# A change to a kernel

A Trainium2 kernel in raw Bass. Each change is traced through the code before it is run; then its result is given, and at the end why.

## The kernel

This version passes the check below. Parts that the changes do not touch are left out, as marked.

~~~python
import concourse.bass as bass
from concourse import mybir
from contextlib import ExitStack
def flamingo_layer(nc, x_in, ctx_in, g_xattn, g_ffn, WqT, bq, WkT, bk, WvT, bv, WoT, bo,
                   gate_w, gate_z, gate_s, up_w, up_z, up_s, down_w, down_z, down_s, out):
    fp32, fp16, bf16, i32 = mybir.dt.float32, mybir.dt.float16, mybir.dt.bfloat16, mybir.dt.int32
    ALU, ACT, AX = mybir.AluOpType, mybir.ActivationFunctionType, mybir.AxisListType
    P = 128
    B, C, T = x_in.shape
    HEADS, WIN = 8, 16
    HD = C // HEADS
    PAD = WIN // 2
    QB = 32
    KW = QB + WIN
    KP = 64
    NJ = T // QB
    HG = 4
    GC = HG * HD
    NQ = 4
    JQ = NJ // NQ
    G = NQ * 2
# ... lines 22 to 25 left out
    NK = T // P
    SC = 2
    NC = F // (P * SC)
    ROWS = B * C
    TB = 1024
    NT = ROWS // TB
    TT = TB // P
    NQT = NT * SC
    QU = 3 * NK
    NU = NQT * QU
    QG = 2 * NK
# ... lines 37 to 43 stand in the diff
    ND = 2 * SC
    NPC = NGU + ND
    ctx = ExitStack()
    with ctx:
        def sb(name, shape, dt, stack=ctx):
            return stack.enter_context(nc.sbuf_tensor(name, shape, dt))
        def sem(name):
            return ctx.enter_context(nc.semaphore(name))
        xT = sb("xT", [P, B, 2, NK, P], fp16)
        ident = sb("ident", [P, P], fp32)
# ... lines 54 to 59 stand in the diff
        att = ExitStack()
        CW = PAD + T + 24
        xt = sb("xt", [P, T], fp32, att)
        ct = sb("ct", [P, CW], fp32, att)
        nat = sb("nat", [P, T], fp32, att)
        k_hl = sb("k_hl", [P, 2, T], fp16, att)
        q_hl = sb("q_hl", [P, 2, T], fp16, att)
        vn = sb("vn", [P, 9, C], fp32, att)
        vn_hl = sb("vn_hl", [P, 9, 2, C], fp16, att)
# ... lines 69 to 96 stand in the diff
        on = sb("on", [P, 2, NJ, HD], fp32, att)
        oT = sb("oT", [P, 2, HALF], fp32, att)
        rows = sb("rows", [P, 2, T], fp32, att)
        att.close()
        raw_w = sb("raw_w", [P, 2, KH, P], i32)
# ... lines 102 to 108 stand in the diff
        d_part = sb("d_part", [P, 2, TB], fp32)
        oacc = sb("oacc", [P, NCT, NT, TB], fp32)
        row_dram = nc.dram_tensor("rows_after_attention", (B, P, T), fp32, kind="Internal").ap()
        pair = [ctx.enter_context(nc.psum_tensor(f"bank{n}", [P, 2, HALF], fp32)) for n in range(4)]
        bank = [pair[n // 2][:, n % 2, :] for n in range(8)]
        proj = bank[0:2]
        score = bank[2:4]
        turned = [ctx_t[:, :].bitcast(fp16) for ctx_t in bank[4:6]]
        mixed = bank[6:8]
        consts_loaded, gates_loaded, wo_loaded = sem("consts_loaded"), sem("gates_loaded"), sem("wo_loaded")
# ... lines 119 to 123 left out
        row_loaded, residual_set, row_kept = sem("row_loaded"), sem("residual_set"), sem("row_kept")
# ... lines 125 to 131 left out
        scores_ready, max_ready, shifted, probs_ready, sum_ready, folded = (
            sem("scores_ready"), sem("max_ready"), sem("shifted"), sem("probs_ready"), sem("sum_ready"),
            sem("folded"))
        probs_turned, pT_ready, pv_ready = sem("probs_turned"), sem("pT_ready"), sem("pv_ready")
        picked = sem("picked")
        rinv_ready, o_scaled, oT_ready, attended = (
            sem("rinv_ready"), sem("o_scaled"), sem("oT_ready"), sem("attended"))
        stats2_done, mv2_done, rstd2_done, row_normed = (
            sem("stats2_done"), sem("mv2_done"), sem("rstd2_done"), sem("row_normed"))
        hi_ready, lo_ready, vn_zeroed = sem("hi_ready"), sem("lo_ready"), sem("vn_zeroed")
# ... lines 142 to 144 left out
        unit_ready, acc_started, summed, silu_ready, hid_ready, h_hi_ready, h_lo_ready = (
            sem("unit_ready"), sem("acc_started"), sem("summed"), sem("silu_ready"), sem("hid_ready"),
# ... lines 147 to 150 left out
        out_turned, out_ready = sem("out_turned"), sem("out_ready")
        stored, oacc_zeroed = sem("stored"), sem("oacc_zeroed")
        N_CONST = 7
        def batches(eng, batch):
            batch(0, 0, 0, 2)
            batch(1, 1, 1, 2)
            with eng.Fori(1, B // 2 - 1) as i:
                batch(2 * i, 0, 2, 2)
                batch(2 * i + 1, 1, 2, 2)
# ... lines 160 to 165 stand in the diff
            return [(b - 1, G + g - n)] if prev else []
        def quarter(u):
            q = u // QU
            return q, q // SC, q % SC, u % QU // 3, u % 3
        def down_unit(c, u):
            x = u // 3 - LAG
            return None if isinstance(c, int) and NQT * NK * c + x < 0 else x
        def count(c, x, mine):
            own = [r for r in range(NK) if ((r + LAG) % NK in D_DVE) == mine]
            return c * NQT * len(own) + x // NK * len(own) + sum(r <= x % NK for r in own)
        def by_dve(x):
            return (x + LAG) % NK in D_DVE
        def down_emptied(c, x):
            return (d_summed if by_dve(x) else d_scaled), count(c, x, by_dve(x))
        def emptied(c, u):
            before = u - 4
            while True:
                cc, v = (c - 1, before + NU) if before < 0 else (c, before)
                if isinstance(cc, int) and cc < 0:
                    return None
                q, t, i, k, m = quarter(v)
                if m < 2 and k == 0:
                    return acc_started, (cc * NQT + q) * 2 + m + 1
                if m < 2:
                    return summed, (cc * NQT + q) * QS + 2 * k + m - 1
                if down_unit(cc, v) is not None:
                    return down_emptied(cc, down_unit(cc, v))
                before -= 4
        def due(c, u, late, last):
# ... lines 195 to 197 left out
            if j < ND:
                return [(c, NGU + j)]
            return [] if last else [(c + 1, j - ND)]
        left = [("down", x) for x in range(NQT * NK - LAG, NQT * NK)]
# ... lines 202 to 205 left out
        def end_emptied(n):
            if n < 4:
                return emptied(NC - 1, NU + n)
# ... lines 209 to 222 left out
        def _(sp):
            sp.dma_start(xt[:, :], x_in[0]).then_inc(x_loaded, 16)
            sp.dma_start(ct[:, PAD:PAD + T], ctx_in[0]).then_inc(ctx_loaded, 16)
# ... lines 226 to 233 left out
            for m, v in enumerate((gate_s, up_s)):
                sp.dma_start(gu_stage[m * NK:(m + 1) * NK, 0:F], v).then_inc(s_loaded, 16)
# ... lines 236 to 241 left out
            def load_ctx(b):
                used, = first_wait(sp, 3 * b)
                sp.wait_ge(v_proj, used)
                sp.dma_start(ct[:, PAD:PAD + T], ctx_in[bass.ds(b, 1)].rearrange("a c t -> (a c) t"))\
                  .then_inc(ctx_loaded, 16)
            def move_k(b, par):
                ready, used = first_wait(sp, b + 1, G * (b - 1))
# ... lines 249 to 251 left out
                for hg in range(2):
                    for copy in range(2):
                        sp.dma_start(ks[GC * copy:GC * copy + GC, par, hg, :, PAD:PAD + T],
                                     k_hl[GC * hg:GC * hg + GC, :, :]).then_inc(k_moved, 16)
            def move_q(b):
# ... lines 257 to 260 left out
                for hg in range(2):
                    for part in range(2):
                        sp.dma_start(qs[GC * part:GC * part + GC, hg, :],
                                     q_hl[GC * hg:GC * hg + GC, part, :]).then_inc(q_moved, 16)
            def place_v(b, par):
                ready, used = first_wait(sp, b + 1, G * (b - 1))
# ... lines 267 to 269 left out
                for d in (0, KP):
                    for dst, src in (
                            (vt[d + PAD:d + KW, par, 0], vn_hl[PAD:KW, 0]),
                            (vt[d:d + KW, par, 4:NJ:4], vn_hl[0:KW, 1:8]),
                            (vt[d:d + KW, par, 1:NJ:4], vn_hl[QB:QB + KW, 0:8]),
                            (vt[d:d + KW, par, 2:NJ:4], vn_hl[2 * QB:2 * QB + KW, 0:8]),
                            (vt[d:d + QB, par, 3:NJ:4], vn_hl[3 * QB:P, 0:8]),
                            (vt[d + QB:d + KW, par, 3:NJ - 1:4], vn_hl[0:WIN, 1:8]),
                            (vt[d + QB:d + QB + PAD, par, NJ - 1], vn_hl[0:PAD, 8])):
                        sp.dma_start(dst, src).then_inc(v_placed, 16)
            def load_row(b, par):
                kept, used = first_wait(sp, 16 * (b - 1), b - 1)
                if not isinstance(b, int) or b > 1:
                    sp.wait_ge(row_kept, kept)
                    sp.wait_ge(row_normed, used)
                sp.dma_start(rows[:, par, :], x_in[bass.ds(b, 1)].rearrange("a c t -> (a c) t"))\
                  .then_inc(row_loaded, 16)
            def keep_row(b, par):
                done, = first_wait(sp, 2 * b + 2)
                sp.wait_ge(attended, done)
                sp.dma_start(row_dram[bass.ds(b, 1)].rearrange("a p n -> (a p) n"), rows[:, par, :])\
                  .then_inc(row_kept, 16)
            def load_piece(c, n, first=False):
                slot = n % 2
                used, = first_wait(sp, c * NPC + n - 1)
                if not first:
                    sp.wait_ge(w_cast, used)
                if n < NGU:
                    ww, zz = ((gate_w, gate_z), (up_w, up_z))[n % 2]
                    col, k = (c * SC + n // 4) * P, n // 2 % 2 * KH
                    src = ww[k * P:(k + KH) * P, bass.ds(col, P)].rearrange("(k p) i -> p k i", p=P)
                    zrc = zz[k:k + KH, bass.ds(col, P)].partition_broadcast(P)
                else:
                    r, col = c * SC + (n - NGU) // 2, n % 2 * KH * P
# ... lines 304 to 308 left out
            def first_weights(pieces):
                for n in pieces:
                    if n == 0:
                        sp.wait_ge(x_normed, B)
                        sp.wait_ge(v_proj, 3 * B)
                        sp.wait_ge(k_moved, 64 * B)
                        sp.wait_ge(q_moved, 64 * B)
                        sp.wait_ge(v_lo, B)
                    load_piece(0, n, n < 2)
# ... lines 318 to 324 left out
            for h in range(HG):
                for hg in range(2):
                    for jj in range(2):
                        lo = QB * h + HD * jj
                        src = HD * (HG * hg + h)
                        sp.dma_start(wo[lo:lo + HD, hg, jj, :], WoT[src:src + HD, :])\
                          .then_inc(wo_loaded, 16)
            sp.wait_ge(zeroed, 7)
            def batch(b, par, prev, next):
                load_row(b, par)
                if not next:
                    first_weights(range(4))
                if next >= 2:
                    load_x(b + 2)
                if next:
                    move_k(b + 1, 1 - par)
                if next >= 2:
                    load_ctx(b + 2)
                if next:
                    move_q(b + 1)
                if prev:
                    keep_row(b - 1, 1 - par)
# ... lines 347 to 354 stand in the diff
                if not last:
                    for n in range(NGU):
                        load_piece(c + 1, n)
            passes(sp, one)
            for b in range(B):
                if b % TT == 0:
                    sp.wait_ge(unit_ready, (NC * NQT - (NT - 1 - b // TT) * SC) * QG)
                sp.dma_start(as_rows(b), row_dram[b]).then_inc(row_back[b // TT], 16)
            for b in range(B):
# ... lines 364 to 367 left out
        def _(pool):
            nc.gpsimd.memset(ct[:, 0:PAD], 0.0).then_inc(zeroed, 1)
            nc.gpsimd.memset(ct[:, PAD + T:CW], 0.0).then_inc(zeroed, 1)
            nc.gpsimd.memset(wo[:, :, :, :], 0.0).then_inc(zeroed, 1)
            nc.gpsimd.memset(ks[:, :, :, :, 0:PAD].rearrange("p a g h k -> p (a g h) k"), 0.0).then_inc(zeroed, 1)
            nc.gpsimd.memset(ks[:, :, :, :, PAD + T:T + WIN].rearrange("p a g h k -> p (a g h) k"), 0.0)\
                .then_inc(zeroed, 1)
            nc.gpsimd.memset(p_hl[:, :, :, :, KW:KP].rearrange("p n j h k -> p (n j h) k"), 0.0).then_inc(zeroed, 1)
# ... lines 376 to 383 left out
            sp_rows, win = spread[0:QB, :, :], window[0:QB, :]
            nc.gpsimd.affine_select(out=sp_rows, in_=sp_rows, compare_op=ALU.not_equal, fill=1.0, base=0,
                                    pattern=[[0, HG], [-1, QB]], channel_multiplier=1).then_inc(masks_made, 1)
# ... lines 387 to 389 left out
            nc.gpsimd.affine_select(out=win, in_=win, compare_op=ALU.is_ge, fill=MASKED, base=WIN - 1,
                                    pattern=[[-1, KW]], channel_multiplier=1).then_inc(masks_made, 1)
            nc.gpsimd.tensor_copy(ident16[:, :], ident[:, :]).then_inc(masks_made, 1)
            for n, lo in enumerate((0, GC)):
                mine = head_of[lo:lo + GC, :]
                nc.gpsimd.affine_select(out=mine, in_=mine, compare_op=ALU.is_ge, fill=0.0, base=0,
                                        pattern=[[-HD, HG]], channel_multiplier=1).then_inc(masks_made, 1)
                pool.wait_ge(masks_made, 6 + 2 * n)
                nc.gpsimd.affine_select(out=mine, in_=mine, compare_op=ALU.is_ge, fill=0.0, base=HD - 1,
                                        pattern=[[HD, HG]], channel_multiplier=-1).then_inc(masks_made, 1)
            pool.wait_ge(masks_made, 9)
            def inverse_std(b, which, moments_ready, used, done):
                now, before = first_wait(pool, b + 1, b)
                pool.wait_ge(moments_ready, now)
                if not isinstance(b, int) or b > 0:
                    pool.wait_ge(used, before)
                nc.gpsimd.tensor_scalar(var_eps[:, which:which + 1], mv[:, which, 1:2], EPS, None, ALU.add)\
                    .then_inc(eps_added[which], 1)
                pool.wait_ge(eps_added[which], b + 1)
                nc.gpsimd.tensor_tensor(rstd[:, which:which + 1], var_eps[:, which:which + 1], minus_half[:, :],
                                        ALU.pow)\
                    .then_inc(done, 1)
# ... lines 412 to 421 left out
            def low_p(b, g):
                n, = first_wait(pool, G * b + g + 1)
                pool.wait_ge(p_hi, n)
                nc.gpsimd.tensor_tensor(p_hl[:, g % NP, :, 1, 0:KW], pr[:, g % 2], p_hl[:, g % NP, :, 0, 0:KW],
                                        ALU.subtract).then_inc(p_lo, 1)
            def fold(b, g):
                for n, half in enumerate((KW // 2, KW // 4)):
                    done, = first_wait(pool, 2 * (G * b + g) + n)
                    if n == 0:
                        pool.wait_ge(p_lo, G * b + g + 1)
# ... lines 432 to 440 left out
            inverse_std(0, 0, mv_done, x_normed, rstd_done)
            nc.gpsimd.memset(vt[:, 1].rearrange("p j h c -> p (j h c)").bitcast(fp32), 0.0).then_inc(zeroed, 1)
# ... lines 443 to 445 left out
            def batch(b, par, prev, next):
                for g in range(G):
                    low_p(b, g)
                    fold(b, g)
                    if g == 0 and next:
                        inverse_std(b + 1, 0, mv_done, x_normed, rstd_done)
                    if g == 2 and next:
                        low_k(b + 1)
                    if g == 3 and next:
                        low_q(b + 1)
                    if g == 5 and prev:
                        inverse_std(b - 1, 1, mv2_done, row_normed, rstd2_done)
                    if g == 6 and next:
                        low_v(b + 1)
# ... lines 460 to 466 stand in the diff
                nc.gpsimd.tensor_tensor(h_lo[:, q % 2, :], acc[:, q % 2, 0, :], h_hi[:, q % 2, :], ALU.subtract)\
                    .then_inc(h_lo_ready, 1)
            def add_down(c, x):
                n = count(c, x, False)
# ... lines 471 to 488 stand in the diff
                    if u % 3 == 2 and x is not None and not by_dve(x):
                        add_down(c, x)
            passes(pool, one)
            low_hidden(NC, -1)
            for kind, x in end:
                if kind == "down" and not by_dve(x):
                    add_down(NC - 1, x)
        @block.scalar
        def _(act):
# ... lines 498 to 501 left out
            nc.scalar.activation(bo_g[:, :], bias[:, 2:3], ACT.Identity, scale=tanh_g[:, 0:1]).then_inc(scaled_bias, 1)
            act.wait_ge(scaled_bias, 1)
            act.wait_ge(zeroed, 6)
            def set_residual(b, par):
                act.wait_ge(row_loaded, 16 * (b + 1))
                nc.scalar.activation(rows[:, par, :], rows[:, par, :], ACT.Identity, bias=bo_g[:, :])\
# ... lines 508 to 533 left out
            def exp(b, g):
                act.wait_ge(shifted, G * b + g + 1)
                nc.scalar.activation(pr[:, g % 2], pr[:, g % 2], ACT.Exp, scale=HD ** -0.5)\
                    .then_inc(probs_ready, 1)
                act.wait_ge(probs_ready, G * b + g + 1)
                if not isinstance(b, int) or b > 0 or g >= NP:
                    act.wait_ge(probs_turned, G * b + g + 1 - NP)
                nc.scalar.activation(p_hl[:, g % NP, :, 0, 0:KW], pr[:, g % 2], ACT.Copy).then_inc(p_hi, 1)
            def take_pT(b, g):
                act.wait_ge(probs_turned, G * b + g + 1)
                if not isinstance(b, int) or b > 0 or g >= 2:
                    act.wait_ge(pv_ready, G * b + g - 1)
                nc.scalar.activation(pT[:, g % 2, :], turned[g % 2], ACT.Copy).then_inc(pT_ready, 1)
            def pick(b, g):
                q, hg = g // 2, g % 2
                act.wait_ge(pv_ready, G * b + g + 1)
# ... lines 550 to 552 left out
                for h in range(HG):
                    lo = QB * h
                    last = nc.scalar.activation(on[lo:lo + QB, hg, q * JQ:(q + 1) * JQ, :],
                                                src[lo:lo + QB, :, HD * h:HD * h + HD], ACT.Copy)
                last.then_inc(picked, 1)
            def take_xT(b):
                for n in range(2):
                    act.wait_ge(xT_ready, 2 * b + n + 1)
                    nc.scalar.activation(xT[:, bass.ds(b, 1), 0, 4 * n:4 * n + 4, :].rearrange("p a k r -> p (a k r)"),
                                         proj[n][:, :], ACT.Copy, scale=XS).then_inc(hi_ready, 1)
            def cast_piece(c, n, par):
                act.wait_ge(zero_taken, c * NPC + n + 1)
                if n < NGU:
                    if not isinstance(c, int) or c >= 2:
                        act.wait_ge(unit_ready, (c - 1) * NQT * QG)
                    k = n // 2 % 2 * KH
                    dst = w_int[:, par, n // 4, n % 2, k:k + KH, :].rearrange("p k i -> p (k i)")
                else:
                    if not isinstance(c, int) or c >= 2:
                        act.wait_ge(down_ready, (c - 1) * NQT * NCT + 1)
                    col = n % 2 * HALF
                    dst = d_int[:, par, (n - NGU) // 2, col:col + HALF]
# ... lines 575 to 581 left out
            nc.scalar.activation(scales[:, :, 0:2, :].rearrange("p n m k -> p n (m k)"),
                                 bank[7][:, 0:F // P * 2 * NK].rearrange("p (n mk) -> p n mk", mk=2 * NK),
                                 ACT.Copy).then_inc(s_kept, 1)
            nc.scalar.activation(scales[:, :, 2, :].rearrange("p n t -> p t n"),
                                 bank[6][:, 0:NCT * (F // P)].rearrange("p (t n) -> p t n", t=NCT),
                                 ACT.Copy).then_inc(s_kept, 1)
            def batch(b, par, prev, next):
                for g in range(G):
                    for at in lag(b, g, 4, prev):
                        pick(*at)
                    if g == 0 and prev >= 2:
                        take_xT(b - 2)
# ... lines 594 to 602 left out
                        take_pT(*at)
                    if g == 4:
                        set_residual(b, par)
                    if g == 5 and next:
                        high_v(b + 1)
                    if not next and g in CAST_AT:
                        cast_piece(0, CAST_AT.index(g), 0)
            batches(act, batch)
            take_xT(B - 2)
            for g in range(4):
# ... lines 613 to 619 stand in the diff
                    act.wait_ge(d_summed, count(c - 1, -1, True))
                nc.scalar.activation(scale[:, par], scales[:, bass.ds(c * SC, SC)], ACT.Copy).then_inc(scale_ready, 1)
            def start(c, u, par):
                q, t, i, k, m = quarter(u)
                act.wait_ge(unit_ready, (c * NQT + q) * QG + m + 1)
                if u == 0:
                    act.wait_ge(scale_ready, c + 1)
                if m == 0 and (not isinstance(c, int) or c > 0 or q >= 2):
                    act.wait_ge(h_lo_ready, c * NQT + q - 1)
                nc.scalar.activation(acc[:, q % 2, m, :], pair[u % 4][:, :, :].rearrange("p h r -> p (h r)"),
                                     ACT.Copy, scale=scale[:, par, i, m, 0:1]).then_inc(acc_started, 1)
            def silu(c, q):
                act.wait_ge(summed, (c * NQT + q + 1) * QS - 1)
                nc.scalar.activation(acc[:, q % 2, 0, :], acc[:, q % 2, 0, :], ACT.Silu, scale=1.0 / XS)\
                    .then_inc(silu_ready, 1)
            def high_hidden(c, q):
                c, q = (c - 1, NQT - 1) if q < 0 else (c, q)
                act.wait_ge(hid_ready, c * NQT + q + 1)
                if not isinstance(c, int) or c > 0 or q >= 2:
                    act.wait_ge(down_ready, (c * NQT + q - 1) * NCT)
                nc.scalar.activation(h_hi[:, q % 2, :], acc[:, q % 2, 0, :], ACT.Copy).then_inc(h_hi_ready, 1)
            def scale_down(c, x, par, slot):
                n = count(c, x, False)
                act.wait_ge(down_ready, c * NQT * NCT + x + 1)
                if not isinstance(n, int) or n > 2:
                    act.wait_ge(d_added, n - 2)
                nc.scalar.activation(d_part[:, (count(0, x, False) - 1) % 2, :],
                                     pair[slot][:, :, :].rearrange("p h r -> p (h r)"), ACT.Copy,
                                     scale=scale[:, par, x // NCT % SC, 2, x % NCT:x % NCT + 1])\
                    .then_inc(d_scaled, 1)
# ... lines 650 to 661 stand in the diff
                        silu(c, u // QU)
                    x = down_unit(c, u)
                    if u % 3 == 2 and x is not None and not by_dve(x):
                        scale_down(c, x, par if x >= 0 else 1 - par, u % 4)
                    for cc, n in due(c, u, 5, last):
                        cast_piece(cc, n, 1 - par if n < NGU else par)
                    if u == NU - 3 and not last:
                        take_scales(c + 1, 1 - par)
            passes(act, one)
# ... lines 671 to 675 left out
        def _(dve):
# ... lines 677 to 697 left out
            def moments_row(b, par):
                whole, before = first_wait(dve, 2 * b + 2, b)
                dve.wait_ge(attended, whole)
                if not isinstance(b, int) or b > 0:
                    dve.wait_ge(row_normed, before)
                    dve.wait_ge(rstd2_done, before)
                moments(b, lambda n: rows[:, par, n * HALF:(n + 1) * HALF], 1, stats2_done, mv2_done)
            def norm_row(b, par, last):
                row = rows[:, par, :]
                dve.wait_ge(rstd2_done, b + 1)
                dve.wait_ge(q_lo, B if last else b + 3)
                if not isinstance(b, int) or b > 0:
                    dve.wait_ge(xT_ready, 2 * b)
                nc.vector.tensor_scalar(xn[:, :], row, mv[:, 1, 0:1], rstd[:, 1:2],
                                        ALU.subtract, ALU.mult).then_inc(row_normed, 1)
            def soften(b, g, v_end=False):
                s = score[g % 2][:, 0:JQ * KW].rearrange("p (j k) -> p j k", k=KW)
                dve.wait_ge(scores_ready, G * b + g + 1)
# ... lines 716 to 718 left out
                dve.wait_ge(max_ready, G * b + g + 1)
                if not isinstance(b, int) or b > 0 or g >= 2:
                    dve.wait_ge(sum_ready, G * b + g - 1)
                nc.vector.tensor_tensor(pr[:, g % 2], s, rmax[:, g % 2, :].unsqueeze(2).to_broadcast([P, JQ, KW]),
                                        ALU.subtract).then_inc(shifted, 1)
            def total(b, g):
                dve.wait_ge(folded, 2 * (G * b + g + 1))
                if g == 0 and (not isinstance(b, int) or b > 0):
                    dve.wait_ge(rinv_ready, b)
                nc.vector.tensor_reduce(rsum[:, g % 2, g // 2 * JQ:(g // 2 + 1) * JQ], pr[:, g % 2, :, 0:KW // 4],
                                        AX.X, ALU.add).then_inc(sum_ready, 1)
            def invert(b):
                dve.wait_ge(sum_ready, G * b + G)
# ... lines 732 to 734 left out
            def turn_o(b):
                dve.wait_ge(picked, G * (b + 1))
                dve.wait_ge(rinv_ready, b + 1)
                o = on[:, :, :, :].rearrange("p g j d -> p (g j) d")
                nc.vector.tensor_tensor(o, o, rinv[:, :].unsqueeze(2).to_broadcast([P, 2 * NJ, HD]), ALU.mult)\
# ... lines 740 to 745 left out
            def add_attention(b, par):
                dve.wait_ge(residual_set, b + 1)
                for jj in range(2):
                    dve.wait_ge(o_proj, 2 * b + jj + 1)
                    row = rows[:, par, :].rearrange("p (j e t) -> p j e t", e=2, t=QB)[:, :, jj, :]
                    nc.vector.scalar_tensor_tensor(
                        out=row, in0=proj[jj].rearrange("p (j t) -> p j t", t=QB), scalar=tanh_g[:, 0:1],
                        in1=row, op0=ALU.mult, op1=ALU.add).then_inc(attended, 1)
            def take_xT(b):
                for n in range(2):
                    dve.wait_ge(hi_ready, 2 * b + n + 1)
                    hi, lo = (xT[:, bass.ds(b, 1), m, 4 * n:4 * n + 4, :].rearrange("p a k r -> p (a k r)")
                              for m in range(2))
                    nc.vector.scalar_tensor_tensor(out=lo, in0=proj[n][:, :], scalar=XS, in1=hi,
                                                   op0=ALU.mult, op1=ALU.subtract).then_inc(lo_ready, 1)
            def take_v(b, n):
# ... lines 762 to 764 left out
                if n == 0:
                    nc.vector.tensor_tensor(vn[0:WIN, 8, :], score[0][0:WIN, JQ * KW:HALF], bv_all[0:WIN, :],
                                            ALU.add).then_inc(v_nat, 1)
                else:
                    nc.vector.tensor_tensor(vn[:, 4 * n - 4:4 * n, :],
                                            proj[n - 1].rearrange("p (n c) -> p n c", c=C),
                                            bv_all[:, :].unsqueeze(1).to_broadcast([P, 4, C]), ALU.add)\
                        .then_inc(v_nat, 1)
            def spread_q(b, half):
                dve.wait_ge(q_moved, 64 * (b + 1))
                if not isinstance(b, int) or b > 0:
                    dve.wait_ge(scores_ready, G * (b - 1) + (half + 1) * (G // 2))
                n = NJ // 2
                for hg in range(2):
                    for h in range(HG):
                        last = nc.vector.tensor_scalar(
                            qm[:, hg, half * n:(half + 1) * n, h, :],
                            qs[:, hg, half * HALF:(half + 1) * HALF].rearrange("p (j t) -> p j t", t=QB),
# ... lines 783 to 787 left out
            nc.vector.memset(vt[:, 0].rearrange("p j h c -> p (j h c)").bitcast(fp32), 0.0).then_inc(vt_zeroed, 1)
# ... lines 789 to 795 left out
            def batch(b, par, prev, next):
                for g in range(G):
# ... lines 798 to 804 left out
                    if g == 0 and prev >= 2:
                        take_xT(b - 2)
# ... lines 807 to 816 left out
                        take_v(b + 1, 2)
                    if g == 5 and prev:
                        add_attention(b - 1, 1 - par)
                        moments_row(b - 1, 1 - par)
                    if g == 6 and prev:
                        norm_row(b - 1, 1 - par, not next)
            batches(dve, batch)
            take_xT(B - 2)
            total(B - 1, G - 2)
# ... lines 826 to 835 stand in the diff
                dve.wait_ge(unit_ready, (c * NQT + q) * QG + 2 * k + m + 1)
                if k == 1:
                    dve.wait_ge(acc_started, (c * NQT + q) * 2 + m + 1)
                else:
                    dve.wait_ge(summed, n - 1)
                into = acc[:, q % 2, m, :]
                nc.vector.scalar_tensor_tensor(
                    out=into, in0=pair[u % 4][:, :, :].rearrange("p h r -> p (h r)"),
                    scalar=scale[:, par, i, m, k:k + 1], in1=into, op0=ALU.mult, op1=ALU.add).then_inc(summed, 1)
            def hidden(c, q):
                dve.wait_ge(silu_ready, c * NQT + q + 1)
                dve.wait_ge(summed, (c * NQT + q + 1) * QS)
                nc.vector.scalar_tensor_tensor(out=acc[:, q % 2, 0, :], in0=acc[:, q % 2, 1, :], scalar=1.0 / XS,
                                               in1=acc[:, q % 2, 0, :], op0=ALU.mult, op1=ALU.mult)\
                    .then_inc(hid_ready, 1)
            def add_down(c, x, par, slot):
                n = count(c, x, True)
                dve.wait_ge(down_ready, c * NQT * NCT + x + 1)
# ... lines 854 to 860 stand in the diff
                nc.vector.scalar_tensor_tensor(out=into, in0=src, scalar=by, in1=into,
                                               op0=ALU.mult, op1=ALU.add).then_inc(d_summed, 1)
            def finish(b, slot):
                dve.wait_ge(out_turned, b + 1)
                if b % TT == 0:
                    dve.wait_ge(row_back[b // TT], 16 * TT)
                nc.vector.scalar_tensor_tensor(
                    out=as_rows(b), in0=pair[slot][:, :, :].rearrange("p h r -> p (h r)"), scalar=tanh_g[:, 1:2],
                    in1=as_rows(b), op0=ALU.mult, op1=ALU.add).then_inc(out_ready, 1)
            def one(c, par, first, last):
# ... lines 871 to 876 stand in the diff
                    if u % QU == QU - 1:
                        hidden(c, u // QU)
            passes(dve, one)
            for n, (kind, x) in enumerate(end):
                if kind == "out":
                    finish(x, n % 4)
                elif by_dve(x):
                    add_down(NC - 1, x, 1, n % 4)
        @block.tensor
        def _(pe):
# ... lines 887 to 904 left out
            def project_v(b, half, free):
                pe.wait_ge(ctx_loaded, 16 * (b + 1))
                bank_free(free)
                for j in range(4):
                    start = (4 * half + j) * P
                    last = nc.tensor.matmul(proj[half][:, j * C:(j + 1) * C], ct[:, start:start + P], wv[:, :],
                                            start=True, stop=True)
                last.then_inc(v_proj, 1)
            def project_v_end(b):
                pe.wait_ge(ctx_loaded, 16 * (b + 1))
                nc.tensor.matmul(score[0][0:QB, JQ * KW:HALF], ct[:, T:T + QB], wv[:, :], start=True, stop=True,
                                 skip_group_check=True).then_inc(v_proj, 1)
            def scores(b, g, par, v_end=False):
# ... lines 918 to 921 left out
                if g == G // 2:
                    pe.wait_ge(q_spread, 2 * b + 2)
                if not isinstance(b, int) or b > 0 or g >= 2:
                    pe.wait_ge(shifted, G * b + g - 1)
                if v_end:
                    project_v_end(b + 1)
                dst = score[g % 2][:, 0:JQ * KW].rearrange("p (j k) -> p j k", k=KW)
                nc.tensor.matmul(dst, spread[:, :, :].rearrange("p h t -> p (h t)"),
                                 window[:, :].unsqueeze(1).to_broadcast([P, JQ, KW]),
                                 start=True, stop=False, skip_group_check=True)
                for j in range(JQ):
                    t = QB * (JQ * q + j)
                    for part in range(2):
                        last = nc.tensor.matmul(dst[:, j, :], qm[:, hg, JQ * q + j, :, :].rearrange("p h t -> p (h t)"),
                                                ks[:, par, hg, part, t:t + KW], start=False,
                                                stop=(j == JQ - 1 and part == 1), skip_group_check=True)
                last.then_inc(scores_ready, 1)
            def turn_probs(b, g):
                pe.wait_ge(p_lo, G * b + g + 1)
                if not isinstance(b, int) or b > 0 or g >= 2:
                    pe.wait_ge(pT_ready, G * b + g - 1)
                for j in range(JQ):
                    last = nc.tensor.transpose(turned[g % 2][:, j * P:(j + 1) * P],
                                               p_hl[:, g % NP, j, :, :].rearrange("p h k -> p (h k)"), ident16[:, :])
                last.then_inc(probs_turned, 1)
            def mix(b, g, par):
                q, hg = g // 2, g % 2
                pe.wait_ge(pT_ready, G * b + g + 1)
                if g == 0:
                    pe.wait_ge(v_placed, 224 * (b + 1))
                if not isinstance(b, int) or b > 0 or g >= 2:
                    pe.wait_ge(picked, G * b + g - 1)
                k = KP + KW
                for j in range(JQ):
                    for part in range(2):
                        last = nc.tensor.matmul(mixed[g % 2][:, j * GC:(j + 1) * GC],
                                                pT[0:k, g % 2, j * P:(j + 1) * P],
                                                vt[0:k, par, q * JQ + j, part, hg * GC:(hg + 1) * GC],
                                                start=(part == 0), stop=(part == 1))
                last.then_inc(pv_ready, 1)
            def project_o(b, free):
                pe.wait_ge(oT_ready, b + 1)
                if isinstance(b, int) and b == 0:
                    pe.wait_ge(wo_loaded, 16 * 16)
                for jj in range(2):
                    bank_free(free(jj))
                    for hg in range(2):
                        last = nc.tensor.matmul(proj[jj][:, :], wo[:, hg, jj, :], oT[:, hg, :],
                                                start=(hg == 0), stop=(hg == 1))
                    last.then_inc(o_proj, 1)
            def turn_x(b, free):
                pe.wait_ge(row_normed, b + 1)
                for n in range(2):
                    bank_free(free(n))
                    for k in range(4):
                        f = (4 * n + k) * P
                        last = nc.tensor.transpose(proj[n][:, k * P:(k + 1) * P], xn[:, f:f + P], ident[:, :])
                    last.then_inc(xT_ready, 1)
# ... lines 980 to 985 left out
            for n in range(F // P):
                last = nc.tensor.transpose(bank[7][:, n * 2 * NK:(n + 1) * 2 * NK], gu_stage[0:2 * NK, n * P:(n + 1) * P],
                                           ident[0:2 * NK, 0:2 * NK])
            for n in range(NCT):
# ... lines 990 to 994 left out
            def batch(b, par, prev, next):
                for g in range(G):
                    scores(b, g, par, g == 2 and next)
                    if g == 0 and prev >= 2:
                        turn_x(b - 2, lambda n: [(attended, 2 * b + n - 3)])
                    if g in (1, 2) and next:
                        project_k(b + 1, lambda n: [(lo_ready, 2 * b + n - 3) if prev >= 2 else (v_nat, 3 * b + 3)],
# ... lines 1002 to 1007 left out
                    if g == 5 and prev:
                        project_o(b - 1, (lambda n: [(v_nat, 3 * b + 5 + n)]) if next else
                                  (lambda n: [(lo_ready, 2 * b + n - 3)]))
                    for at in lag(b, g, 2, prev):
                        turn_probs(*at)
                    for at in lag(b, g, 3, prev):
                        mix(*at, par if g >= 3 else 1 - par)
            batches(pe, batch)
            turn_x(B - 2, lambda n: [(attended, 2 * B + n - 3)])
            for g in range(3):
# ... lines 1018 to 1026 stand in the diff
                        last = nc.tensor.matmul(dst[:, h, :], weights, rows_of(h, part),
                                                start=(part == 0), stop=(part == 1))
                return last
            def gate_up(c, u, par):
                q, t, i, k, m = quarter(u)
                if t == 0 and k in (0, KH):
                    pe.wait_ge(w_cast, c * NPC + 4 * i + (1 + m if k == 0 else 3 + m))
                half = TT // 2
                integer_product(pair[u % 4], w_int[:, par, i, m, k, :],
                                lambda h, part: xT[:, t * TT + h * half:t * TT + (h + 1) * half, part, k, :])\
                    .then_inc(unit_ready, 1)
            def down(c, x, par, slot):
                q, i = x // NCT, x // NCT % SC
                if x % NCT == 0:
                    pe.wait_ge(h_lo_ready, c * NQT + q + 1)
                    if q // SC % NT == 0:
                        pe.wait_ge(w_cast, c * NPC + NGU + 2 * i + 2)
                col = x % NCT * P
# ... lines 1045 to 1047 left out
            def turn_out(b, slot):
                if b % TT == 0:
                    x = NQT * NCT - 1 - (NT - 1 - b // TT) * SC * NCT
                    pe.wait_ge(d_summed, count(NC - 1, x, True))
                    pe.wait_ge(d_added, count(NC - 1, x, False))
                r = b % TT * P
                for ct_ in range(NCT):
                    last = nc.tensor.transpose(pair[slot][:, ct_ // 4, ct_ % 4 * P:(ct_ % 4 + 1) * P],
                                               oacc[:, ct_, b // TT, r:r + P], ident[:, :])
                last.then_inc(out_turned, 1)
# ... lines 1058 to 1065 stand in the diff
                    if u % 3 < 2:
                        gate_up(c, u, par)
                    else:
                        down(c, x, par if x >= 0 else 1 - par, u % 4)
            passes(pe, one)
            for n, (kind, x) in enumerate(end):
                pe.wait_ge(*end_emptied(n))
                if kind == "down":
                    down(NC - 1, x, 1, n % 4)
                else:
# ... lines 1076 to 1081 left out
def kernel(**inputs):
# ... lines 1083 to 1088 left out
    for name in _INS:
        a = _np.asarray(inputs[name])
        a = _np.ascontiguousarray(a.T if name in _TRANSPOSED else a)
# ... lines 1092 to 1097 left out
~~~

## The check

Each version is built for the chip and then run in the instruction-level simulator with its race detector on. The run must end, and the outputs must be finite and agree with the reference within bounds. A version can fail by a data race, a semaphore race, a deadlock, NaN or inf, wrong values, a read of memory that it has not written, or a refusal by the build. The simulator fills memory that was never written with NaN and refuses most reads of bytes that still belong to an earlier tile.

## Change 1, to the kernel above

~~~diff
--- before.py
+++ after.py
@@ -37,7 +37,7 @@
     QS = QG - 2
     NCT = T // P
     LAG = NK + 3
-    D_DVE = (0, 1)
+    D_DVE = (2, 7)
     XS = 256.0
     KH = NK // 2
     NGU = 4 * SC
@@ -54,6 +54,7 @@
         gates = sb("gates", [P, 2], fp32)
         tanh_g = sb("tanh_g", [P, 2], fp32)
         scales = sb("scales", [P, F // P, 3, NK], fp32)
+        scale = sb("scale", [P, 2, SC, 3, NK], fp32)
         def as_rows(b, n=1):
             return xT[:, b:b + n].rearrange("p b h k r -> p (b h k r)").bitcast(fp32)
         gu_stage, d_stage = as_rows(B - 4, 4), as_rows(B - 5)
@@ -69,28 +70,28 @@
         wq = sb("wq", [P, C], fp32, att)
         wk = sb("wk", [P, C], fp32, att)
         wv = sb("wv", [P, C], fp32, att)
-        wo = sb("wo", [P, 2, 2, C], fp32, att)
         bias = sb("bias", [P, 3], fp32, att)
-        bo_g = sb("bo_g", [P, 1], fp32, att)
         bv_all = sb("bv_all", [P, C], fp32, att)
         head_of = sb("head_of", [P, HG], fp32, att)
         ident16 = sb("ident16", [P, P], fp16, att)
         spread = sb("spread", [P, HG, QB], bf16, att)
         window = sb("window", [P, KW], bf16, att)
+        qs = sb("qs", [P, 2, T], fp16, att)
+        qm = sb("qm", [P, 2, NJ, HG, QB], fp16, att)
+        ks = sb("ks", [P, 2, 2, 2, T + WIN], fp16, att)
+        vt = sb("vt", [P, 2, NJ, 2, C], fp16, att)
+        NP = 2
+        p_hl = sb("p_hl", [P, NP, JQ, 2, KP], fp16, att)
+        pT = sb("pT", [P, 2, JQ * P], fp16, att)
+        wo = sb("wo", [P, 2, 2, C], fp32, att)
+        bo_g = sb("bo_g", [P, 1], fp32, att)
         xn = sb("xn", [P, T], fp32, att)
         stats = sb("stats", [P, 2, 2, 6], fp32, att)
         mv = sb("mv", [P, 2, 2], fp32, att)
         var_eps = sb("var_eps", [P, 2], fp32, att)
         minus_half = sb("minus_half", [P, 1], fp32, att)
         rstd = sb("rstd", [P, 2], fp32, att)
-        qs = sb("qs", [P, 2, T], fp16, att)
-        qm = sb("qm", [P, 2, NJ, HG, QB], fp16, att)
-        ks = sb("ks", [P, 2, 2, 2, T + WIN], fp16, att)
-        vt = sb("vt", [P, 2, NJ, 2, C], fp16, att)
         pr = sb("pr", [P, 2, JQ, KW], fp32, att)
-        NP = 2
-        p_hl = sb("p_hl", [P, NP, JQ, 2, KP], fp16, att)
-        pT = sb("pT", [P, 2, JQ * P], fp16, att)
         rmax = sb("rmax", [P, 2, JQ], fp32, att)
         rsum = sb("rsum", [P, 2, NJ], fp32, att)
         rinv = sb("rinv", [P, 2 * NJ], fp32, att)
@@ -102,7 +103,6 @@
         raw_z = sb("raw_z", [P, 2, KH, P], i32)
         w_int = sb("w_int", [P, 2, SC, 2, NK, P], fp16)
         d_int = sb("d_int", [P, 2, SC, T], fp16)
-        scale = sb("scale", [P, 2, SC, 3, NK], fp32)
         acc = sb("acc", [P, 2, 2, TB], fp32)
         h_hi = sb("h_hi", [P, 2, TB], fp16)
         h_lo = sb("h_lo", [P, 2, TB], fp16)
@@ -160,6 +160,8 @@
             batch(B - 2, 0, 2, 1)
             batch(B - 1, 1, 2, 0)
         ZERO_AT, CAST_AT = (1, 2, 4, 5, 7), (2, 3, 5, 6)
+        LAST_O, LAST_ADD, LAST_STD, LAST_NORM, LAST_TURN, LAST_XT = 8, 9, 10, 15, 20, 21
+        ZERO_SUMS_AT, EARLY_TILES = (1, 4, 7, 12, 25, 29, 31, 34), 4
         def lag(b, g, n, prev):
             if g >= n:
                 return [(b, g - n)]
@@ -347,8 +349,9 @@
                 if next:
                     place_v(b + 1, 1 - par)
             batches(sp, batch)
+            first_weights((4, 5))
             keep_row(B - 1, 1)
-            first_weights(range(4, NGU))
+            first_weights((6, 7))
             def one(c, par, first, last):
                 for n in range(NGU, NPC):
                     load_piece(c, n)
@@ -460,7 +463,6 @@
                     if not next and g in ZERO_AT:
                         take_zero(0, ZERO_AT.index(g))
             batches(pool, batch)
-            inverse_std(B - 1, 1, mv2_done, row_normed, rstd2_done)
             def low_hidden(c, q):
                 c, q = (c - 1, NQT - 1) if q < 0 else (c, q)
                 pool.wait_ge(h_hi_ready, c * NQT + q + 1)
@@ -471,18 +473,28 @@
                 pool.wait_ge(d_scaled, n)
                 if not isinstance(n, int) or n > 1:
                     pool.wait_ge(d_added, n - 1)
+                else:
+                    pool.wait_ge(oacc_zeroed, NCT)
                 part = d_part[:, (count(0, x, False) - 1) % 2, :]
                 into = oacc[:, x % NCT, x // NCT // SC % NT, :]
                 nc.gpsimd.tensor_tensor(into, into, part, ALU.add).then_inc(d_added, 1)
             for n in range(len(ZERO_AT), NGU):
                 take_zero(0, n)
-            pool.wait_ge(row_kept, 16 * B)
-            nc.gpsimd.memset(oacc[:, :, :, :], 0.0).then_inc(oacc_zeroed, 1)
-            pool.wait_ge(oacc_zeroed, 1)
+            def zero_sums(tile):
+                if tile == 0:
+                    pool.wait_ge(unit_ready, 1)
+                if tile == EARLY_TILES:
+                    pool.wait_ge(row_kept, 16 * B)
+                    pool.wait_ge(lo_ready, 2 * B)
+                nc.gpsimd.memset(oacc[:, tile], 0.0).then_inc(oacc_zeroed, 1)
             def one(c, par, first, last):
                 for u in range(NU):
                     for at in due(c, u, 0, last):
                         take_zero(*at)
+                    if first and u in ZERO_SUMS_AT:
+                        zero_sums(ZERO_SUMS_AT.index(u))
+                    if first and u == LAST_STD:
+                        inverse_std(B - 1, 1, mv2_done, row_normed, rstd2_done)
                     if u % QU == 4 and not (first and u == 4):
                         low_hidden(c, u // QU - 1)
                     x = down_unit(c, u)
@@ -613,7 +625,6 @@
                 for at in lag(B, g, 2, True) if g < 2 else ():
                     take_pT(*at)
                 pick(B - 1, G - 4 + g)
-            take_xT(B - 1)
             def take_scales(c, par):
                 if not isinstance(c, int) or c >= 2:
                     act.wait_ge(summed, (c - 1) * NQT * QS)
@@ -650,12 +661,13 @@
             act.wait_ge(s_kept, 2)
             for n in range(len(CAST_AT), NGU):
                 cast_piece(0, n, 0)
-            act.wait_ge(lo_ready, 2 * B)
             take_scales(0, 0)
             def one(c, par, first, last):
                 for u in range(NU):
                     if u % QU < 2:
                         start(c, u, par)
+                    if first and u == LAST_XT:
+                        take_xT(B - 1)
                     if u % QU == 3 and not (first and u == 3):
                         high_hidden(c, u // QU - 1)
                     if u % QU == QU - 2:
@@ -826,10 +838,6 @@
             total(B - 1, G - 1)
             invert(B - 1)
             turn_o(B - 1)
-            add_attention(B - 1, 1)
-            moments_row(B - 1, 1)
-            norm_row(B - 1, 1, True)
-            take_xT(B - 1)
             def add_unit(c, u, par):
                 q, t, i, k, m = quarter(u)
                 n = (c * NQT + q) * QS + 2 * k + m - 2
@@ -854,7 +862,7 @@
                 if not isinstance(n, int) or n > 1:
                     dve.wait_ge(d_summed, n - 1)
                 else:
-                    dve.wait_ge(oacc_zeroed, 1)
+                    dve.wait_ge(oacc_zeroed, NCT)
                 into = oacc[:, x % NCT, x // NCT // SC % NT, :]
                 src = pair[slot][:, :, :].rearrange("p h r -> p (h r)")
                 by = scale[:, par, x // NCT % SC, 2, x % NCT:x % NCT + 1]
@@ -871,6 +879,13 @@
                 for u in range(NU):
                     if u % 3 < 2 and u % QU >= 3:
                         add_unit(c, u, par)
+                    if first and u == LAST_ADD:
+                        add_attention(B - 1, 1)
+                        moments_row(B - 1, 1)
+                    if first and u == LAST_NORM:
+                        norm_row(B - 1, 1, True)
+                    if first and u == LAST_XT:
+                        take_xT(B - 1)
                     x = down_unit(c, u)
                     if u % 3 == 2 and x is not None and by_dve(x):
                         add_down(c, x, par if x >= 0 else 1 - par, u % 4)
@@ -1018,9 +1033,10 @@
                 for at in lag(B, g, 2, True) if g < 2 else ():
                     turn_probs(*at)
                 mix(B - 1, G - 3 + g, 1)
-            project_o(B - 1, lambda n: [(lo_ready, 2 * B + n - 3)])
-            turn_x(B - 1, lambda n: [(attended, 2 * B + n - 1)])
-            pe.wait_ge(lo_ready, 2 * B)
+            pe.wait_ge(lo_ready, 2 * B - 2)
+            pe.wait_ge(shifted, G * B)
+            pe.wait_ge(pT_ready, G * B)
+            pe.wait_ge(picked, G * B)
             def integer_product(dst, weights, rows_of):
                 for h in range(2):
                     for part in range(2):
@@ -1058,8 +1074,15 @@
             def one(c, par, first, last):
                 for u in range(NU):
                     x = down_unit(c, u)
+                    if first and u in (LAST_O, LAST_TURN):
+                        pe.wait_ge(*emptied(c, u))
+                        project_o(B - 1, lambda n: []) if u == LAST_O else turn_x(B - 1, lambda n: [])
                     if u % 3 == 2 and x is None:
                         continue
+                    if first and u == LAST_O + 4:
+                        pe.wait_ge(attended, 2 * B)
+                    if first and u == LAST_TURN + 4:
+                        pe.wait_ge(lo_ready, 2 * B)
                     wait = emptied(c, u)
                     if wait:
                         pe.wait_ge(*wait)
~~~

### Trace

1. The hunks, in order.
 - `D_DVE` goes from (0, 1) to (2, 7). This shifts down units between VectorE (`d_summed`) and ScalarE plus Pool (`d_scaled`, `d_added`).
 - `scale` moves out of the region after `att.close()` and becomes permanent.
 - `wo`, `bo_g`, `qs`, `qm`, `ks`, `vt`, `p_hl`, `pT` are reordered inside `att`.
 - New constants: LAST_O 8, LAST_ADD 9, LAST_STD 10, LAST_NORM 15, LAST_TURN 20, LAST_XT 21, `ZERO_SUMS_AT`, `EARLY_TILES` 4.
 - SP: pieces 4, 5, then `keep_row(B - 1, 1)`, then pieces 6, 7.
 - Pool: `inverse_std(B-1, 1)` moves into pass 0. The single `oacc` memset becomes eight, counted by `oacc_zeroed`.
 - ScalarE: `take_xT(B-1)` moves to u = 21, and the `lo_ready` wait before `take_scales` goes.
 - VectorE: `add_attention`, `moments_row`, `norm_row` and `take_xT` of B-1 move to u = 9, 15, 21. `oacc_zeroed` is now waited to `NCT`.
 - PE: `project_o` and `turn_x` of B-1 move to u = 8 and 20, on `proj` (banks 0 and 1, which are `pair[0]`). New waits stand at entry and at u = 12 and 24.

2. Sizes. HALF is one bank's 512 fp32, so T = 1024 (P·T fits the two-bank reads). NK = NCT = 8, QU = 24, NGU = 4·SC = 8, ND = 4. `gu_stage` spans four rows of 1024 fp32, which has room for F up to 4096.

3. Do the early `oacc` tiles hit live `att` tensors? Take B = 16 (NT = 2). Offsets from the start of `att`, small tensors padded to 32 bytes: `ks` 53024 to 69664, `vt` to 102432, `p_hl` to 106528, `pT` to 110624, `wo` to 112672, then `bo_g`, `xn`, the statistics, `pr`, `on`, `oT`, and `rows` to 137056. After the close: `raw_w`, `raw_z` to 8192, `w_int` to 24576, `d_int` to 32768, `acc` to 49152, `h_hi`, `h_lo` to 57344, `d_part` to 65536, `oacc` from there in tiles of 8192. Tiles 0 to 3 end at 98304, inside `ks` and `vt`. Their readers are the last PE matmuls, and `pool.wait_ge(unit_ready, 1)` follows them, since matmuls start and complete in program order (the Trainium skill, "TensorE: Matmul & The Clock Gate"). Tiles 4 to 7 cover `wo`, `xn`, `oT` and part of `rows`; they wait for `row_kept` 16·B and `lo_ready` 2·B. With NT = 2 this closes.

4. Does `acc` (32768 to 49152) hit `qs` or `qm` too early? `start` waits for `unit_ready`, which PE raises after its last `scores`; `spread_q` finished before those scores. Closed.

5. Is `pair[0]` free for `project_o` at u = 8? `emptied(0, 8)` looks at v = 4, which is k = 1, m = 1, so it gives `summed` >= 2, the drain of unit 4. Unit 8 has u % 3 == 2 and `down_unit` None (8//3 - 11 < 0), so it is skipped. The next user, unit 12, waits for `attended` 2·B. At u = 20, `emptied` gives v = 16, k = 5, m = 1: `summed` >= 10. Unit 24 waits for `lo_ready` 2·B. Bank use closes.

6. Are the waits between PE and VectorE around u = 8 to 12 acyclic on their own? PE issues `project_o` at 8, then units 9 and 10, and waits for `attended` at 12. VectorE does `add_unit(9)`, then `add_attention(B-1)`, which needs `o_proj` from PE's u = 8. No cycle between these two. Both do, however, depend on `acc_started`: `emptied(0, 4)` gives `acc_started` >= 1, so PE cannot issue unit 4, nor `project_o` behind it, without ScalarE. VectorE's `add_unit(0, 3)` (k = 1, m = 0) has `dve.wait_ge(acc_started, ... + m + 1)`, value 1, and stands before u = 9 as well.

7. What must ScalarE do before its first `start`? After its batches it runs the unchanged lines

 `for n in range(len(CAST_AT), NGU): cast_piece(0, n, 0)`

 `CAST_AT` has four entries and NGU = 8, so this is n = 4, 5, 6, 7. Only then come `take_scales(0, 0)` and `passes(act, one)`, where `start(0, 0)` raises `acc_started`. `cast_piece(0, 6, 0)` opens with `act.wait_ge(zero_taken, c * NPC + n + 1)`, that is `zero_taken` >= 7.

8. Who raises `zero_taken` to 7? Pool's `take_zero(0, 6)`, in `for n in range(len(ZERO_AT), NGU)`, n = 5, 6, 7, before its pass. The body of `take_zero` is left out. Its input is piece 6, which SP loads, so it must wait for that load; without such a wait it would take bytes of slot 0 that the DMA had not landed.

9. When does SP issue piece 6? Its order is now `first_weights((4, 5))`, `keep_row(B - 1, 1)`, `first_weights((6, 7))`. Pieces 4 and 5 need `w_cast` 3 and 4, from casts made in the last batch: fine. `keep_row` has `done, = first_wait(sp, 2 * b + 2)` and `sp.wait_ge(attended, done)`. With b = B-1 that is `attended` >= 2·B. The wait sits on SP's sequencer, so everything behind it in SP's stream, piece 6 included, is not issued.

10. When does `attended` reach 2·B? In `batches`, `add_attention(b - 1, ...)` runs at g == 5 for b = 1 to B-1, giving 2·(B-1). The last two increments came before the passes in the old code. Now they come at `u == LAST_ADD`, u = 9 of pass 0. On the way VectorE meets `add_unit` at u = 3, 4, 6, 7, 9. At u = 3 it waits for `acc_started` >= 1, and nothing else on VectorE precedes it with those increments.

11. The chain closes:
 - ScalarE at `cast_piece(0, 6)` waits for Pool's `zero_taken` 7.
 - Pool at `take_zero(0, 6)` waits for piece 6.
 - SP waits in `keep_row(B-1)` for `attended` 2·B, which stands at 2·B - 2.
 - VectorE waits at u = 3 for `acc_started` 1.
 - `acc_started` comes only from ScalarE's `start`, behind the cast.

 PE is stuck too: it issues units 0, 1 and 3, then waits at unit 4 for `acc_started` 1, so `o_proj` stays at 2·(B-1). Could another order break it? Each wait is in its engine's own fixed program, so no timing helps.

12. Did the passing code avoid this? There `add_attention(B-1)` needed only `project_o`, which PE issued before any unit. `attended` reached 2·B with no `acc_started`, and SP went on to pieces 4 to 7. The move creates the dependence.

13. Remaining places. Pool's pass-0 `inverse_std` at u = 10 and ScalarE's `take_xT` at 21 are never reached. `oacc_zeroed` >= 8 before the first down addition agrees with eight memsets; the last is at u = 34. The first down unit is x = 0 at u = 35, since 33//3 - 11 = 0 and 35 % 3 == 2. That is consistent. The `scale` move removes the overlap that `lo_ready` protected, so dropping that wait is sound.

14. Weighing. No race stands out in steps 3 to 5. The cycle of step 11 is certain on every schedule and is met before the first `start`. The only unprinted link is the body of `take_zero`, whose need for the loaded piece is plain from its use. The forecast is that the run stops with SP, Pool, ScalarE, VectorE and PE all waiting.

Verdict before the run: it deadlocks (chance of passing: 4 in 100).

### Result

The version deadlocked.

~~~text
DeadlockException: Deadlock detected!
simulate(): machine quiescent with 40 timeline(s) still parked — deadlock:
  core 0 I-1736: parked on SemWait { wait: SyncWait { sync_type: semaphore, id: 164, ant_name: Some("raw0_loaded"), wait_mode: sem_ge_imm, wait_value: Some(128), wait_reg: None }, receive_overhead_ns: 35 }
  core 0 I-3269: parked on SemWait { wait: SyncWait { sync_type: semaphore, id: 166, ant_name: Some("zero_taken"), wait_mode: sem_ge_imm, wait_value: Some(7), wait_reg: None }, receive_overhead_ns: 8 }
[cut]
~~~

## Trying a fix

Step 11 found this ring. `zero_taken` at 7 is ScalarE's wait in `cast_piece(0, 6, 0)`. `raw0_loaded` at 128 is likely Pool's wait for piece 6, the fourth load into slot 0. The rest of the message is cut. Pieces 6 and 7 must be issued before `keep_row`.

~~~diff
--- before.py
+++ after.py
@@ -350,7 +350,6 @@
                     place_v(b + 1, 1 - par)
             batches(sp, batch)
-            first_weights((4, 5))
+            first_weights(range(4, NGU))
             keep_row(B - 1, 1)
-            first_weights((6, 7))
             def one(c, par, first, last):
                 for n in range(NGU, NPC):
~~~

Pieces 6 and 7 wait only for `w_cast` 5 and 6, so all four casts finish and `start` raises `acc_started`. VectorE then reaches `add_attention` and frees `keep_row`. Piece 8 now stands behind `attended` 2·B, which needs only the first four casts on PE and ScalarE's starts at u = 0 and 1. The left-out part of `due` could place a cast too early. A second fault in the moved work, hidden by the deadlock, is the other risk. Chance of passing: 80 in 100.

The patched version passed the check.

The run confirms that the ring is gone and the moved work passes; no chip run was made. The patch cures the fault. It gives up the split of SP's pieces around `keep_row`, whose row store now queues behind pieces 6 and 7. The forecast left `due` open, since part of it is not printed. Its "first four casts on PE" is false: up to u = 9, `1 + m if k == 0` asks for `w_cast` 1 and 2; 3 and 4 come at u = 12 and 13. ScalarE's starts, though, stand behind all eight of its casts, so `attended` 2·B needs pieces 6 and 7 as well.

## Why change 1 failed

The deciding rule comes from the code: each engine's waits stand in its own program order, so a wait holds back everything behind it. Before the change, `project_o` and `add_attention` for the last batch came ahead of all units, so `keep_row(B - 1, 1)` ended without any `start`. A chip would hang too (not run); the Trainium skill, "Debugging Trainium Hangs", lists unsatisfiable semaphore waits as a cause.

The trace in hindsight. The forecast was right, and steps 7 to 11 decided it. Two side remarks are too strong: step 12 says that `add_attention(B-1)` needed only `project_o`, but it also waits for `residual_set`, which the last batch meets, and step 14 calls `take_zero` the only unprinted link although the body of `first_wait` is left out too. Recounted: `emptied(0, 8)` gives `summed` 2, `emptied(0, 20)` gives 10, the first down unit is at u = 35, and the byte offsets of step 3 add up for B = 16, which is an assumed value. Step 8 inferred the load wait in the left-out body of `take_zero`; the park on `raw0_loaded` supports it. The trace named no second fault, and none showed. The patched version keeps the moved `scale`, the split memsets and the dropped `lo_ready` wait, so the simulator did not object to them; no run tested any of them alone.

To carry over. When work that raises a semaphore is moved into a later loop, list every queue that waits on that semaphore and check whether anything issued behind that wait, such as a weight load, is needed before the loop can reach the moved work.
